# A change to a kernel

A Trainium2 kernel in Tile for eight cores. Each change is traced through the code before it is run; then its result is given, and at the end why.

## The inputs

From the reference program:

~~~python
kernel_name = 'mk_macaron_d1_jaxref_r4_d1dc18'
~~~

The reference program's inputs, by name, type and shape, before any split over the cores:

~~~text
L0_attn_x: bfloat16 [16, 512, 256]
L0_attn_Wq: bfloat16 [256, 256]
L0_attn_bq: bfloat16 [256]
L0_attn_Wk: bfloat16 [256, 256]
L0_attn_bk: bfloat16 [256]
L0_attn_Wv: bfloat16 [256, 256]
L0_attn_bv: bfloat16 [256]
L0_attn_Wo: bfloat16 [256, 256]
L0_attn_bo: bfloat16 [256]
L0_ffn_sim_matrix: bfloat16 [256, 16]
L0_ffn_gates: bfloat16 [16]
L0_ffn_q_proj: bfloat16 [16, 256, 64]
L0_ffn_k_proj: bfloat16 [16, 256, 64]
L0_ffn_v_proj: bfloat16 [16, 256, 64]
L0_ffn_o_proj: bfloat16 [16, 64, 256]
~~~

## The kernel

This version passes the check below. Parts that the changes do not touch are left out, as marked.

~~~python
import math
import concourse.bass as bass
import concourse.tile as tile
from concourse import mybir
from concourse.masks import make_identity, make_causal_mask
F32 = mybir.dt.float32
BF = mybir.dt.bfloat16
I16 = mybir.dt.int16
U16 = mybir.dt.uint16
ACT = mybir.ActivationFunctionType
ALU = mybir.AluOpType
AX = mybir.AxisListType
NCORES = 8
NB = 2
L = 512
C = 256
NE = 16
HD = 64
NH = 16
TOPK = 31
LN2 = math.log(2.0)
SC = 7168.0
BIG = 128.0
LO, HI = 10240.0, 12032.0
MAGIC = 12582912.0
TG = TOPK - 0.5
K1 = SC / ((HI - LO) * 62.0)
K2 = SC / 180.0
def input_shard_spec():
    return {"L0_attn_x": (("core_a", "core_b", "hbm"), None, None)}
def bc(ap, shape):
    return ap.to_broadcast(shape)
def kernel(tc, ins, outs):
    nc = tc.nc
    out = outs[0]
    from contextlib import ExitStack
    with ExitStack() as es:
        es.enter_context(nc.allow_low_precision(reason="bf16 operands"))
        es.enter_context(nc.allow_non_contiguous_dma(reason="small weight loads"))
        K(tc, ins, out, es).run()
class K:
    def __init__(self, tc, ins, out, es):
        self.tc, self.nc, self.ins, self.out = tc, tc.nc, ins, out
        self.const = es.enter_context(tc.tile_pool(name="const", bufs=1))
        self.big = es.enter_context(tc.tile_pool(name="bigsb", bufs=1))
        self.wk = es.enter_context(tc.tile_pool(name="wk", bufs=1))
        self.sm = es.enter_context(tc.tile_pool(name="sm", bufs=2))
        self.ab = es.enter_context(tc.tile_pool(name="ab", bufs=2))
        self.pe = es.enter_context(tc.tile_pool(name="pe", bufs=2, space=bass.MemoryType.PSUM))
        self.pd = es.enter_context(tc.tile_pool(name="pd", bufs=2, space=bass.MemoryType.PSUM))
        self.pm = es.enter_context(tc.tile_pool(name="pmm", bufs=2, space=bass.MemoryType.PSUM))
        self.pf = es.enter_context(tc.tile_pool(name="pf", bufs=2, space=bass.MemoryType.PSUM))
    def pse(self, shape=(128, 512), dt=F32):
        return self.pe.tile(list(shape), dt, tag="pe", name="pe")
    def psd(self, shape=(128, 512), dt=F32):
        return self.pd.tile(list(shape), dt, tag="pd", name="pd")
    def psm(self, shape=(128, 512), dt=F32):
        return self.pm.tile(list(shape), dt, tag="pm", name="pm")
    def psf(self, tag):
        return self.pf.tile([128, 512], F32, tag=tag, name=tag)
    def setup(self):
        nc, ins, const = self.nc, self.ins, self.const
# ... lines 63 to 65 left out
        self.xin = self.ab.tile([128, 8, C], BF, name="xin", tag="MN")
        sim = const.tile([128, 2, NE], BF, name="sim")
        gt = const.tile([1, NE], BF, name="gt")
        self.wqk = const.tile([128, 2, NE, 128], BF, name="wqk")
        self.wv = const.tile([128, 2, NE, HD], BF, name="wv")
        self.wo_e = const.tile([128, 8, C], BF, name="wo_e")
# ... lines 72 to 80 left out
        self.ident = const.tile([128, 128], BF, name="ident")
# ... lines 82 to 85 left out
        self.causal = const.tile([128, 128], BF, name="causal")
        make_causal_mask(nc, self.causal[:], -30000.0)
        wnat = self.ab.tile([128, 4, 2, C], BF, name="wnat", tag="MN")
        bqb = const.tile([128, 4], BF, name="bqb")
        nc.vector.memset(bqb[:], 0.0)
        bvc = const.tile([128, 2], BF, name="bvc")
        bo = const.tile([1, C], BF, name="bo")
# ... lines 93 to 101 left out
        self.X = [self.big.tile([128, 4, C], F32, name=f"X{b}") for b in range(NB)]
        for b in range(NB):
            (nc.vector if b == 0 else nc.gpsimd).tensor_copy(out=self.X[b][:], in_=self.xin[:, b * 4:b * 4 + 4, :])
        self.epsb = const.tile([128, 1], F32, name="epsb")
        nc.vector.memset(self.epsb[:], 1e-5)
        self.nbias = const.tile([128, 1], F32, name="nbias")
        nc.vector.memset(self.nbias[:], 20.0 * LN2)
        self.nbias2 = const.tile([128, 1], F32, name="nbias2")
        nc.vector.memset(self.nbias2[:], 20.0 * LN2 - math.log(16.0))
        self.tiny = const.tile([128, 1], F32, name="tiny")
        nc.vector.memset(self.tiny[:], 1e-18)
        self.flag = const.tile([128, 16], F32, name="flag")
        nc.vector.memset(self.flag[:], 0.0)
        self.dmax = const.tile([128, 16], F32, name="dmax")
        nc.vector.memset(self.dmax[:], 0.0)
        self.iota8 = const.tile([128, 8], F32, name="iota8")
        for i in range(8):
            nc.vector.memset(self.iota8[:, i:i + 1], float(i))
        self.bd = const.tile([128, 128], BF, name="bd")
# ... lines 121 to 123 left out
        self.hm = const.tile([128, 4, 128], BF, name="hm")
# ... lines 125 to 127 left out
        ones = const.tile([128, 128], BF, name="ones")
        nc.vector.memset(ones[:], 1.0)
        self.ones = ones
        self.sel = const.tile([16, 16, 128], BF, name="sel")
        nc.vector.tensor_copy(out=self.sel[:], in_=self.ident[0:16, 0:16].unsqueeze(2).to_broadcast([16, 16, 128]))
        simf = const.tile([128, 2, NE], F32, name="simf")
        nc.vector.tensor_copy(out=simf[:], in_=sim[:])
        simsqf = const.tile([128, 2, NE], F32, name="simsqf")
        nc.vector.tensor_mul(out=simsqf[:], in0=simf[:], in1=simf[:])
        onesf = const.tile([128, 128], F32, name="onesf")
        nc.vector.memset(onesf[:], 1.0)
        ps = self.psm()
        for ct in range(2):
            nc.tensor.matmul(ps[:, 0:NE], onesf[:], simsqf[:, ct, :], start=(ct == 0), stop=(ct == 1))
        ss = const.tile([128, NE], F32, name="ss")
# ... lines 143 to 145 left out
        self.simn = const.tile([128, 2, NE], BF, name="simn")
        nc.vector.tensor_mul(out=self.simn[:], in0=simf[:], in1=ss[:].unsqueeze(1).to_broadcast([128, 2, NE]))
        ps = self.psm()
        nc.tensor.matmul(ps[:, 0:NE], ones[0:1, :], gt[:], start=True, stop=True)
        self.sig = const.tile([128, NE], F32, name="sig")
# ... lines 151 to 154 left out
    def setup_attn(self):
        nc, const = self.nc, self.const
        wnat, bqb, bvc, bo = self.raw
        self.wqT = const.tile([128, 2, 4, 4, 32], BF, name="wqT")
        self.wkT = const.tile([128, 2, 4, 4, 32], BF, name="wkT")
        nc.vector.memset(self.wqT[:], 0.0)
        nc.vector.memset(self.wkT[:], 0.0)
        self.wvT = const.tile([128, 2, C], BF, name="wvT")
        self.woT = const.tile([128, 2, C], BF, name="woT")
# ... lines 164 to 176 left out
        self.bq4 = const.tile([128, 4], F32, name="bq4")
        nc.vector.tensor_scalar_mul(out=self.bq4[:], in0=bqb[:], scalar1=0.25)
        ps = self.psm()
        for ct in range(2):
            nc.tensor.matmul(ps[0:1, 0:C], bvc[:, ct:ct + 1], self.woT[:, ct, :], start=(ct == 0), stop=(ct == 1))
        self.brow = const.tile([1, C], BF, name="brow")
        nc.vector.tensor_add(out=self.brow[:], in0=ps[0:1, 0:C], in1=bo[:])
    def layernorm_T(self, b, want_rn):
        nc = self.nc
        X = self.X[b]
        st = self.sm.tile([128, 4, 6], F32, tag="st", name="st")
        mv = self.sm.tile([128, 4, 2], F32, tag="mv", name="mv")
# ... lines 189 to 191 left out
        lnv = self.sm.tile([128, 4], F32, tag="lnv", name="lnv")
        rstd = self.sm.tile([128, 4], F32, tag="rstd", name="rstd")
# ... lines 194 to 196 left out
        if want_rn:
            u = self.sm.tile([128, 4], F32, tag="u", name="u")
            rn = self.sm.tile([128, 4], F32, tag="rn", name="rn")
# ... lines 200 to 204 left out
        xn = self.wk.tile([128, 4, C], BF, tag="xn", name="xn", bufs=1)
# ... lines 206 to 208 left out
        ps = self.psm((128, 2, L), BF)
# ... lines 210 to 212 left out
        hT = self.wk.tile([128, 2, L], BF, tag="hT", name="hT", bufs=2)
        nc.vector.tensor_copy(out=hT[:], in_=ps[:])
        return hT, rn
    def ffn(self, b, acc=None):
        nc = self.nc
        hT, rn = self.layernorm_T(b, True)
        ps = self.psm()
# ... lines 220 to 224 left out
        def gtile(nm, dt=F32):
            return self.sm.tile(S4, dt, tag=nm, name=nm, bufs=2)
# ... lines 227 to 230 left out
        m8 = self.sm.tile([128, 4, 8], F32, tag="m8", name="m8")
        for t in range(4):
            nc.vector.max(out=m8[:, t, :], in_=lg[:, t, :])
        gm = self.sm.tile([128, 4], F32, tag="gm", name="gm")
        nc.vector.tensor_scalar_max(out=gm[:], in0=m8[:, :, 0], scalar1=0.0)
        inact = self.sm.tile([128, 4], F32, tag="inact", name="inact")
# ... lines 237 to 240 left out
        M = gtile("M")
# ... lines 242 to 247 left out
        sm_ = self.sm.tile([128, 4], F32, tag="sm_", name="sm_")
# ... lines 249 to 255 left out
        rwT = self.wk.tile([16, L], BF, tag="rwT", name="rwT")
        nc.vector.tensor_copy(out=rwT[:], in_=pst[:])
        psqk, psv = [(acc or self.psm)() for _ in range(2)]
        G = {}
        def scale(e):
            rwb = self.wk.tile([128, L], BF, tag="rwb", name="rwb", bufs=2)
            psr = self.pse()
            nc.tensor.matmul(psr[:], self.sel[:, e, :], rwT[:], start=True, stop=True)
            nc.scalar.copy(out=rwb[:], in_=psr[:])
            G[e] = self.wk.tile([128, 2, L], BF, tag="G", name="G", bufs=2)
            nc.vector.tensor_mul(out=G[e][:], in0=hT[:], in1=rwb[:].unsqueeze(1).to_broadcast([128, 2, L]))
        scale(0)
        scale(1)
        for e in range(NE):
            if e + 2 < NE:
                scale(e + 2)
            for ct in range(2):
                first, last = (e == 0 and ct == 0), (e == 15 and ct == 1)
                nc.tensor.matmul(psqk[:], self.wqk[:, ct, e, :], G[e][:, ct, :], start=first, stop=last)
                for t in range(4):
                    nc.tensor.matmul(psv[:, t * HD:(t + 1) * HD], G[e][:, ct, t * 128:(t + 1) * 128], self.wv[:, ct, e, :],
                                     start=(first and t == 0), stop=last, skip_group_check=True)
            if e % 2:
                yield
        qk = self.wk.tile([128, L], BF, tag="qk", name="qk")
        nc.scalar.copy(out=qk[:], in_=psqk[:])
        v2 = self.wk.tile([128, 4, 2, HD], BF, tag="v2", name="v2")
        nc.vector.tensor_copy(out=v2[:], in_=psv[:, 0:256].rearrange("p (t d) -> p t d", d=HD).unsqueeze(2).to_broadcast([128, 4, 2, HD]))
        psk = self.psm()
        nc.tensor.matmul(psk[0:64, :], self.ident[64:128, 64:128], qk[64:128, :], start=True, stop=True)
        kT = self.wk.tile([64, L], BF, tag="kT", name="kT")
        nc.scalar.mul(out=kT[:], in_=psk[0:64, :], mul=0.125)
        PT = self.ab.tile([128, 4, L], BF, tag="D", name="PT", bufs=16)
        for qt in range(4):
            n = (qt + 1) * 128
            pss = self.pse()
            nc.tensor.matmul(pss[:, 0:n], qk[0:64, qt * 128:(qt + 1) * 128], kT[:, 0:n], start=True, stop=False)
            nc.tensor.matmul(pss[:, n - 128:n], self.ident[:], self.causal[:], start=False, stop=True)
            nm = self.sm.tile([128, 1], F32, tag="nm", name="nm")
            nc.vector.tensor_reduce(out=nm[:], in_=pss[:, 0:n], axis=AX.X, op=ALU.max, negate=True)
            P = self.wk.tile([128, L], BF, tag="P", name="P", bufs=2)
            rs = self.sm.tile([128, 1], F32, tag="rs", name="rs")
            nc.scalar.activation(out=P[:, 0:n], in_=pss[:, 0:n], func=ACT.Exp, bias=nm[:], accum_out=rs[:])
            nc.vector.reciprocal(out=rs[:], in_=rs[:])
            nc.vector.tensor_scalar_mul(out=P[:, 0:n], in0=P[:, 0:n], scalar1=rs[:])
            pt = self.psm((128, 4, 128), BF)
            for kt in range(qt + 1):
                nc.tensor.transpose(pt[:, kt, :], P[:, kt * 128:(kt + 1) * 128], self.ident[:])
            nc.vector.tensor_copy(out=PT[:, 0:qt + 1, qt * 128:(qt + 1) * 128], in_=pt[:, 0:qt + 1, :])
            yield
        psa = self.psm()
        for kt in range(4):
            nc.tensor.matmul(psa[:, kt * 128:L], v2[:, kt, :, :].rearrange("p a b -> p (a b)"), PT[:, kt, kt * 128:L],
                             start=(kt == 0), stop=(kt == 3))
        aT = self.wk.tile([128, L], BF, tag="aT", name="aT")
        nc.scalar.copy(out=aT[:], in_=psa[:])
        pso = [(acc or self.psm)() for _ in range(2)]
        mx = {}
        def mix(kt):
            psr = self.pse()
            nc.tensor.matmul(psr[:], self.sel[:].rearrange("p e n -> p (e n)")[:, kt * 256 + 64:kt * 256 + 192], rwT[:], start=True, stop=True)
            rwb2 = self.wk.tile([128, L], BF, tag="rwb", name="rwb2", bufs=2)
            nc.scalar.copy(out=rwb2[:], in_=psr[:])
            mx[kt] = self.wk.tile([128, L], BF, tag="mx", name="mx", bufs=2)
            nc.vector.tensor_mul(out=mx[kt][:], in0=aT[:], in1=rwb2[:])
        mix(0)
        mix(1)
        for kt in range(8):
# ... lines 324 to 333 left out
    def attn_begin(self, b):
        nc = self.nc
        hT, _ = self.layernorm_T(b, False)
        VA = self.wk.tile([128, 4, NH, 17], BF, tag="VA", name="VA", bufs=2)
# ... lines 338 to 346 left out
        hs = self.sm.tile([128, 2], F32, tag="hs", name="hs")
        nc.vector.reduce_sum(out=hs[:], in_=hT[:], axis=AX.X)
        nc.vector.tensor_scalar_mul(out=hs[:], in0=hs[:], scalar1=1.0 / L)
        hC = self.wk.tile([128, 2, L], BF, tag="hC", name="hC", bufs=1)
        for ct in range(2):
            nc.vector.tensor_scalar(out=hC[:, ct, :], in0=hT[:, ct, :], scalar1=hs[:, ct:ct + 1], scalar2=None, op0=ALU.subtract)
        return dict(b=b, hT=hT, hC=hC, VA=VA, P=[])
    def project(self, B):
        nc, wk, hT, hC = self.nc, self.wk, B["hT"], B["hC"]
        QT, KT, cbd = [], [], []
        for g in range(4):
            QT.append(wk.tile([128, L], BF, tag="QT", name="QT", bufs=8))
            KT.append(wk.tile([128, L], BF, tag="KT", name="KT", bufs=8))
            psq = self.psm()
            for ct in range(2):
                nc.tensor.matmul(psq[:], self.wqT[:, ct, g, :, :].rearrange("p a b -> p (a b)"), hT[:, ct, :], start=(ct == 0), stop=(ct == 1))
            nc.scalar.activation(out=QT[g][:], in_=psq[:], func=ACT.Identity, scale=0.25, bias=self.bq4[:, g:g + 1])
            psk = self.psm()
            for ct in range(2):
                nc.tensor.matmul(psk[:], self.wkT[:, ct, g, :, :].rearrange("p a b -> p (a b)"), hC[:, ct, :], start=(ct == 0), stop=(ct == 1))
            nc.vector.tensor_copy(out=KT[g][:], in_=psk[:])
            if g % 2:
                yield
        Kn = self.ab.tile([128, 4, L], BF, tag="D", name="Kn", bufs=16)
        for t in range(4):
            psn = self.psm()
            for ct in range(2):
                nc.tensor.matmul(psn[:], hC[:, ct, t * 128:(t + 1) * 128], self.wkT[:, ct, :, :, :].rearrange("p g a b -> p (g a b)"),
                                 start=(ct == 0), stop=(ct == 1))
            if t % 2:
                nc.scalar.copy(out=Kn[:, t, :], in_=psn[:])
            else:
                nc.vector.tensor_copy(out=Kn[:, t, :], in_=psn[:])
        yield
        for g in range(4):
            psc = self.psm()
            for t in range(4):
                nc.tensor.matmul(psc[:, 0:128], Kn[:, t, g * 128:(g + 1) * 128], Kn[:, t, g * 128:(g + 1) * 128], start=(t == 0), stop=(t == 3))
            cbd.append(wk.tile([128, 128], BF, tag="cbd", name="cbd", bufs=4))
            nc.vector.scalar_tensor_tensor(out=cbd[g][:], in0=psc[:, 0:128], scalar=1.0 / L, in1=self.bd[:], op0=ALU.mult, op1=ALU.mult)
        yield
        for g in range(4):
            psy = self.psm()
            nc.tensor.matmul(psy[:], cbd[g][:], QT[g][:], start=True, stop=True)
            Z = wk.tile([128, L], BF, tag="pj", name="Z", bufs=3)
            nc.vector.tensor_mul(out=Z[:], in0=psy[:], in1=QT[g][:])
            psz = self.psm()
            nc.tensor.matmul(psz[:], self.bd[:], Z[:], start=True, stop=True)
            rs = wk.tile([128, L], BF, tag="pj", name="rsd", bufs=3)
            nc.scalar.activation(out=rs[:], in_=psz[:], func=ACT.Ln, bias=self.tiny[:])
            rsb = wk.tile([128, L], BF, tag="pj", name="rsb", bufs=3)
            nc.scalar.activation(out=rsb[:], in_=rs[:], func=ACT.Exp, scale=-0.5)
            QN = wk.tile([128, L], BF, tag="QN", name="QN", bufs=6)
            nc.vector.tensor_mul(out=QN[:], in0=QT[g][:], in1=rsb[:])
            B["P"].append(dict(QT=QT[g], QN=QN, KT=KT[g]))
            yield
    def per_head(self, Q, qt, tag, bufs):
        t = self.wk.tile([128, 4, 128], BF, tag=tag, name=tag, bufs=bufs)
        self.nc.gpsimd.tensor_tensor(out=t[:], in0=Q[:, qt * 128:(qt + 1) * 128].unsqueeze(1).to_broadcast([128, 4, 128]),
                                     in1=self.hm[:], op=ALU.mult)
        return t
    def s16(self, nm, bufs=2):
        return self.sm.tile([128, 16], F32, tag=nm, name=nm, bufs=bufs)
    def fold(self, fo, base, w, M, first, last):
        n = L // w
        for c in range(n):
            self.nc.tensor.matmul(fo[:, base:base + 4 * w].rearrange("p (t k) -> p t k", t=4), self.ident[:],
                                  M[:, :, c * w:(c + 1) * w], start=(first and c == 0), stop=(last and c == n - 1), skip_group_check=True)
    def gen_score(self, st):
        nc, ts, tt, stt = self.nc, self.ts, self.tt, self.stt
        D = [self.ab.tile([128, 4, L], I16, tag="D", name="D", bufs=16) for _ in range(4)]
        st["D"] = D
        fo = self.psf("fo")
        qt, P = st["qt"], st["B"]["P"]
        for hg in range(4):
            while len(P) <= hg:
                yield
            KT = P[hg]["KT"]
            Qh = self.per_head(P[hg]["QN"], qt, "QNh", 3)
            for j in range(4):
                ps = self.psd()
                nc.tensor.matmul(ps[:], Qh[:, j, :], KT[:], start=True, stop=True)
                nc.scalar.activation(out=D[hg][:, j, :], in_=ps[:], func=ACT.Copy, scale=SC)
            yield
            M = self.ab.tile([128, 4, L], BF, tag="M", name="M", bufs=2)
            ts(out=M[:], in0=D[hg][:], scalar1=LO, scalar2=HI, op0=ALU.max, op1=ALU.min)
            self.fold(fo, hg * 128, 32, M, hg == 0, hg == 3)
            yield
        ta = self.s16("ta")
        nc.vector.reduce_sum(out=ta[:], in_=fo[:].rearrange("p (t k) -> p t k", t=16), axis=AX.X)
        ts(out=ta[:], in0=ta[:], scalar1=K1, scalar2=float(round((LO + HI) / 2 - K1 * (L * LO + TG * (HI - LO))) + MAGIC), op0=ALU.mult, op1=ALU.add)
        ts(out=ta[:], in0=ta[:], scalar1=-MAGIC, scalar2=None, op0=ALU.add)
        st["ta"] = ta
    def narrow(self, st):
        nc, ts, tt, stt = self.nc, self.ts, self.tt, self.stt
        D, ta = st["D"], st["ta"]
        fo = self.psf("fo")
        for j in range(4):
            M = self.ab.tile([128, 4, L], BF, tag="M", name="M", bufs=2)
            for i in range(4):
                k = j * 4 + i
                ts(out=M[:, i, :], in0=D[j][:, i, :], scalar1=ta[:, k:k + 1], scalar2=None, op0=ALU.is_ge)
            self.fold(fo, j * 128, 32, M, j == 0, j == 3)
            if j % 2:
                yield
        ca = self.s16("ca")
        nc.vector.reduce_sum(out=ca[:], in_=fo[:].rearrange("p (t k) -> p t k", t=16), axis=AX.X)
        nb = self.s16("nb")
        stt(out=nb[:], in0=ca[:], scalar=K2, in1=ta[:], op0=ALU.mult, op1=ALU.add)
        ts(out=nb[:], in0=nb[:], scalar1=-1.0, scalar2=float(round(TG * K2) + MAGIC), op0=ALU.mult, op1=ALU.add)
        ts(out=nb[:], in0=nb[:], scalar1=-MAGIC, scalar2=0.5, op0=ALU.add, op1=ALU.add)
        st["nb"] = nb
    def select(self, st):
        nc, ts, tt, stt = self.nc, self.ts, self.tt, self.stt
        D, nb = st["D"], st["nb"]
        acc, dv, sg, of, ix = [self.s16(n) for n in ("acc", "dv", "sg", "of", "ix")]
        m8 = self.sm.tile([128, 16, 8], F32, tag="m8s", name="m8s")
        for k in range(16):
            jk = self.wk.tile([128, L], BF, tag="jk", name="jk", bufs=1)
            nc.scalar.activation(out=jk[:], in_=D[k // 4][:, k % 4, :], func=ACT.Sign, bias=nb[:, k:k + 1], accum_out=acc[:, k:k + 1])
            if k % 8 == 7:
                yield
        for hf in range(2):
            a, d, g, o, x, n = [t[:, 8 * hf:8 * hf + 8] for t in (acc, dv, sg, of, ix, nb)]
            ts(out=g, in0=a, scalar1=2 * TG - L, scalar2=-2.0, op0=ALU.is_ge, op1=ALU.mult)
            ts(out=d, in0=a, scalar1=0.5, scalar2=L / 2 - TG, op0=ALU.mult, op1=ALU.add)
            ts(out=g, in0=g, scalar1=1.0, scalar2=None, op0=ALU.add)
            stt(out=x, in0=d, scalar=-1.0, in1=d, op0=ALU.mult, op1=ALU.max)
            tt(out=o, in0=g, in1=n, op=ALU.mult)
            ts(out=o, in0=o, scalar1=-0.5, scalar2=None, op0=ALU.add)
            for k2 in range(4 * hf, 4 * hf + 4):
                y = self.ab.tile([128, 2, L], I16, tag="y", name="y", bufs=2)
                for i in range(2):
                    k = 2 * k2 + i
                    nc.gpsimd.tensor_scalar(out=y[:, i, :], in0=D[k // 4][:, k % 4, :], scalar1=sg[:, k:k + 1], scalar2=of[:, k:k + 1], op0=ALU.mult, op1=ALU.add)
                    nc.vector.max(out=m8[:, k, :], in_=y[:, i, :].bitcast(U16))
                if k2 % 2:
                    yield
        oh = self.sm.tile([128, 16, 8], F32, tag="oh", name="oh")
        stt(out=oh[:], in0=ix[:].unsqueeze(2).to_broadcast([128, 16, 8]), scalar=-0.5,
            in1=self.iota8[:].unsqueeze(1).to_broadcast([128, 16, 8]), op0=ALU.add, op1=ALU.is_equal)
        tt(out=oh[:], in0=oh[:], in1=m8[:], op=ALU.mult)
        T = self.s16("T")
        nc.vector.reduce_sum(out=T[:], in_=oh[:], axis=AX.X)
        nb = self.s16("nb")
        ts(out=T[:], in0=T[:], scalar1=-65536.0, scalar2=None, op0=ALU.add)
        stt(out=nb[:], in0=of[:], scalar=-1.0, in1=of[:], op0=ALU.mult, op1=ALU.min)
        tt(out=self.flag[:], in0=self.flag[:], in1=T[:], op=ALU.min)
        tt(out=self.flag[:], in0=self.flag[:], in1=nb[:], op=ALU.min)
        tt(out=T[:], in0=T[:], in1=of[:], op=ALU.subtract)
        tt(out=T[:], in0=T[:], in1=sg[:], op=ALU.mult)
        st["T"] = T
    def gen_attend(self, st):
        nc, ts, tt, stt = self.nc, self.ts, self.tt, self.stt
        b, qt, D, T, P, VA = st["B"]["b"], st["qt"], st["D"], st["T"], st["B"]["P"], st["B"]["VA"]
        ctx = self.wk.tile([128, C], BF, tag="ctx", name="ctx", bufs=2)
        for hg in range(4):
            KT = P[hg]["KT"]
            Qh = self.per_head(P[hg]["QT"], qt, "QTh", 2)
            MN = self.ab.tile([128, 4, L], BF, tag="MN", name="MN", bufs=2)
            for j in range(4):
                k = hg * 4 + j
                ts(out=MN[:, j, :], in0=D[hg][:, j, :], scalar1=T[:, k:k + 1], scalar2=-BIG, op0=ALU.is_lt, op1=ALU.mult)
            ET = self.ab.tile([128, 4, L], BF, tag="ET", name="ET", bufs=2)
            for kt in range(4):
                ps = self.pse()
                nc.tensor.matmul(ps[:], KT[:, kt * 128:(kt + 1) * 128], Qh[:].rearrange("p a b -> p (a b)"), start=True, stop=True)
                for j in range(4):
                    nc.tensor.matmul(ps[:, j * 128:(j + 1) * 128], MN[:, j, kt * 128:(kt + 1) * 128], self.ident[:], start=False, stop=True,
                                     skip_group_check=True)
                nc.scalar.activation(out=ET[:, kt, :], in_=ps[:], func=ACT.Exp)
                if kt % 2:
                    yield
            av = self.psm()
            for j in range(4):
                for kt in range(4):
                    nc.tensor.matmul(av[:, j * 17:j * 17 + 17], ET[:, kt, j * 128:(j + 1) * 128], VA[:, kt, hg * 4 + j, :],
                                     start=(kt == 0), stop=(kt == 3))
            avv = av[:, 0:68].rearrange("p (h d) -> p h d", h=4)
            dm = self.dmax[:, hg * 4:hg * 4 + 4]
            tt(out=dm, in0=avv[:, :, 16], in1=dm, op=ALU.max)
            rc = self.sm.tile([128, 4], F32, tag="rc4", name="rc4")
            nc.vector.reciprocal(out=rc[:], in_=avv[:, :, 16])
            nc.vector.tensor_mul(out=ctx[:, hg * 64:hg * 64 + 64].rearrange("p (h d) -> p h d", h=4), in0=avv[:, :, 0:16],
                                 in1=rc[:].unsqueeze(2).to_broadcast([128, 4, 16]))
        yield
        ps = self.psm((128, 2, 128), BF)
        for ct in range(2):
            nc.tensor.transpose(ps[:, ct, :], ctx[:, ct * 128:(ct + 1) * 128], self.ident[:])
        cT = self.wk.tile([128, 2, 128], BF, tag="cTt", name="cTt", bufs=2)
        nc.scalar.copy(out=cT[:], in_=ps[:])
        pso = self.psm((128, C))
        for ct in range(2):
            nc.tensor.matmul(pso[:], cT[:, ct, :], self.woT[:, ct, :], start=(ct == 0), stop=False)
        nc.tensor.matmul(pso[:], self.ones[0:1, :], self.brow[:], start=False, stop=True)
        xs = self.X[b][:, qt, :]
        nc.vector.tensor_add(out=xs, in0=pso[:], in1=xs)
    def ffn_tile(self, b, t, kv, mine):
        nc = self.nc
        X = self.X[b][:, t, :]
        sm, wk = self.sm, self.wk
        def small(nm, n, dt=F32):
            return sm.tile([128, n], dt, tag=nm + "t", name=nm + "t", bufs=2)
        st, mv, lnv, rstd, u, rn = small("st", 6), small("mv", 2), small("lnv", 1), small("rstd", 1), small("u", 1), small("rn", 1)
        nc.vector.bn_stats(out=st[:], in_=X)
        nc.vector.bn_aggr(out=mv[:], in_=st[:])
        nc.scalar.activation(out=lnv[:], in_=mv[:, 1:2], func=ACT.Ln, bias=self.epsb[:])
        nc.scalar.activation(out=rstd[:], in_=lnv[:], func=ACT.Exp, scale=-0.5)
        xn = wk.tile([128, C], BF, tag="xnt", name="xnt")
        nc.vector.tensor_scalar(out=xn[:], in0=X, scalar1=mv[:, 0:1], scalar2=rstd[:], op0=ALU.subtract, op1=ALU.mult)
        nc.vector.tensor_mul(out=u[:], in0=rstd[:], in1=rstd[:])
        nc.vector.tensor_mul(out=u[:], in0=u[:], in1=mv[:, 1:2])
        nc.vector.tensor_scalar_max(out=u[:], in0=u[:], scalar1=1e-24 / 256.0)
        nc.scalar.activation(out=u[:], in_=u[:], func=ACT.Ln, scale=float(2.0 ** 40))
        nc.scalar.activation(out=rn[:], in_=u[:], func=ACT.Exp, scale=-0.5, bias=self.nbias2[:])
        ps = self.psm((128, 2, 128), BF)
        for ct in range(2):
            nc.tensor.transpose(ps[:, ct, :], xn[:, ct * 128:(ct + 1) * 128], self.ident[:])
        hT = wk.tile([128, 2, 128], BF, tag="hTt", name="hTt")
        nc.vector.tensor_copy(out=hT[:], in_=ps[:])
        yield
        ps = self.psm()
        for ct in range(2):
            nc.tensor.matmul(ps[:, 0:NE], hT[:, ct, :], self.simn[:, ct, :], start=(ct == 0), stop=(ct == 1))
        lg, fb, M, ex = small("lg", NE), small("fb", NE), small("M", NE), small("ex", NE)
        m8, gm, inact, s_ = small("m8", 8), small("gm", 1), small("inact", 1), small("s_", 1)
        nc.vector.scalar_tensor_tensor(out=lg[:], in0=ps[:, 0:NE], scalar=rn[:], in1=self.sig[:], op0=ALU.mult, op1=ALU.subtract)
        nc.vector.max(out=m8[:], in_=lg[:])
        nc.vector.tensor_scalar_max(out=gm[:], in0=m8[:, 0:1], scalar1=0.0)
        nc.vector.tensor_single_scalar(out=inact[:], in_=m8[:, 0:1], scalar=0.0, op=ALU.is_le)
        nc.vector.tensor_scalar(out=fb[:], in0=lg[:], scalar1=m8[:, 1:2], scalar2=inact[:], op0=ALU.is_ge, op1=ALU.mult)
        nc.vector.scalar_tensor_tensor(out=M[:], in0=lg[:], scalar=0.0, in1=fb[:], op0=ALU.is_gt, op1=ALU.max)
        nc.vector.tensor_scalar(out=ex[:], in0=lg[:], scalar1=0.0, scalar2=gm[:], op0=ALU.max, op1=ALU.subtract)
        nc.scalar.activation(out=ex[:], in_=ex[:], func=ACT.Exp)
        nc.vector.tensor_mul(out=ex[:], in0=ex[:], in1=M[:])
        nc.vector.reduce_sum(out=s_[:], in_=ex[:], axis=AX.X)
        nc.vector.reciprocal(out=s_[:], in_=s_[:])
        rw = small("rw", NE, BF)
        nc.vector.tensor_scalar_mul(out=rw[:], in0=ex[:], scalar1=s_[:])
        pst = self.psm((16, 128), BF)
        nc.tensor.transpose(pst[:], rw[:], self.ident[:])
        rwT = wk.tile([16, 128], BF, tag="rwTt", name="rwTt")
        nc.vector.tensor_copy(out=rwT[:], in_=pst[:])
        yield
        pq = self.psm()
        G = {}
        def scale(c):
            psr = self.pse((128, 4, 128))
            for i in range(4):
                nc.tensor.matmul(psr[:, i, :], self.sel[:, 4 * c + i, :], rwT[:], start=True, stop=True)
            rwb = wk.tile([128, 4, 128], BF, tag="rwb", name="rwbt", bufs=2)
            nc.scalar.copy(out=rwb[:], in_=psr[:])
            G[c] = wk.tile([128, 2, 4, 128], BF, tag="G", name="Gt", bufs=2)
            nc.vector.tensor_mul(out=G[c][:], in0=hT[:].unsqueeze(2).to_broadcast([128, 2, 4, 128]),
                                 in1=rwb[:].unsqueeze(1).to_broadcast([128, 2, 4, 128]))
        scale(0)
        scale(1)
        for c in range(4):
            if c + 2 < 4:
                scale(c + 2)
            for i in range(4):
                for ct in range(2):
                    e = 4 * c + i
                    first, last = (e == 0 and ct == 0), (e == 15 and ct == 1)
                    nc.tensor.matmul(pq[:, 0:128], self.wqk[:, ct, e, :], G[c][:, ct, i, :], start=first, stop=last, skip_group_check=True)
                    nc.tensor.matmul(pq[:, 128:128 + HD], G[c][:, ct, i, :], self.wv[:, ct, e, :], start=False, stop=last, skip_group_check=True)
            yield
        kT, v2 = kv[0], kv[1]
        qk = wk.tile([128, 128], BF, tag="qkt", name="qkt")
        nc.scalar.copy(out=qk[:], in_=pq[:, 0:128])
        nc.vector.tensor_copy(out=v2[:, t, :, :], in_=pq[:, 128:128 + HD].unsqueeze(1).to_broadcast([128, 2, HD]))
        psk = self.psm()
        nc.tensor.matmul(psk[0:64, 0:128], self.ident[64:128, 64:128], qk[64:128, :], start=True, stop=True)
        nc.scalar.mul(out=kT[:, t * 128:(t + 1) * 128], in_=psk[0:64, 0:128], mul=0.125)
        n = (t + 1) * 128
        pss = self.pse()
        nc.tensor.matmul(pss[:, 0:n], qk[0:64, :], kT[:, 0:n], start=True, stop=False)
        nc.tensor.matmul(pss[:, n - 128:n], self.ident[:], self.causal[:], start=False, stop=True)
        nm, rs = small("nm", 1), small("rs", 1)
        nc.vector.tensor_reduce(out=nm[:], in_=pss[:, 0:n], axis=AX.X, op=ALU.max, negate=True)
        P = wk.tile([128, L], BF, tag="P", name="Pt", bufs=2)
        nc.scalar.activation(out=P[:, 0:n], in_=pss[:, 0:n], func=ACT.Exp, bias=nm[:], accum_out=rs[:])
        nc.vector.reciprocal(out=rs[:], in_=rs[:])
        nc.vector.tensor_scalar_mul(out=P[:, 0:n], in0=P[:, 0:n], scalar1=rs[:])
        pt = self.psm((128, 4, 128), BF)
        for kt in range(t + 1):
            nc.tensor.transpose(pt[:, kt, :], P[:, kt * 128:(kt + 1) * 128], self.ident[:])
        PT = wk.tile([128, 4, 128], BF, tag="PTt", name="PTt")
        nc.vector.tensor_copy(out=PT[:, 0:t + 1, :], in_=pt[:, 0:t + 1, :])
        psa = self.psm()
        for kt in range(t + 1):
            nc.tensor.matmul(psa[:, 0:128], v2[:, kt, :, :].rearrange("p a b -> p (a b)"), PT[:, kt, :], start=(kt == 0), stop=(kt == t))
        aT = wk.tile([128, 128], BF, tag="aTt", name="aTt")
        nc.scalar.copy(out=aT[:], in_=psa[:, 0:128])
        yield
        pso = self.psm((128, C))
        mx = {}
        for c in range(2):
            psr = self.pse((128, 4, 128))
            for i in range(4):
                kt = 4 * c + i
                nc.tensor.matmul(psr[:, i, :], self.sel[:].rearrange("p e n -> p (e n)")[:, kt * 256 + 64:kt * 256 + 192], rwT[:], start=True, stop=True)
            rwb = wk.tile([128, 4, 128], BF, tag="rwb", name="rwb2t", bufs=2)
            nc.scalar.copy(out=rwb[:], in_=psr[:])
            mx[c] = wk.tile([128, 4, 128], BF, tag="mx", name="mxt", bufs=2)
            nc.vector.tensor_mul(out=mx[c][:], in0=aT[:].unsqueeze(1).to_broadcast([128, 4, 128]), in1=rwb[:])
        for kt in range(8):
            nc.tensor.matmul(pso[:], mx[kt // 4][:, kt % 4, :], self.wo_e[:, kt, :], start=(kt == 0), stop=(kt == 7))
        nc.vector.scalar_tensor_tensor(out=mine, in0=pso[:], scalar=0.5, in1=X, op0=ALU.mult, op1=ALU.add)
    def unsafe(self):
        nc, ts, tt = self.nc, self.ts, self.tt
        f = self.sm.tile([128, 2], F32, tag="f", name="f")
        nc.vector.tensor_reduce(out=f[:, 0:1], in_=self.flag[:], axis=AX.X, op=ALU.min)
        nc.vector.tensor_reduce(out=f[:, 1:2], in_=self.dmax[:], axis=AX.X, op=ALU.max)
        ts(out=f[:, 0:1], in0=f[:, 0:1], scalar1=-16383.0, scalar2=None, op0=ALU.is_lt)
        ts(out=f[:, 1:2], in0=f[:, 1:2], scalar1=1e26, scalar2=None, op0=ALU.is_gt)
        fb = self.sm.tile([128, 1], BF, tag="fb1", name="fb1")
        tt(out=fb[:], in0=f[:, 0:1], in1=f[:, 1:2], op=ALU.max)
        fw = self.sm.tile([128, 16], BF, tag="fw", name="fw", bufs=1)
        nc.vector.tensor_copy(out=fw[:], in_=fb[:].to_broadcast([128, 16]))
        fall = self.sm.tile([128, 8, 16], BF, tag="fall", name="fall", bufs=1)
        with self.tc.collective(replica_groups=[list(range(8))], shared_outs=[fall[:]], sems=1) as cc:
            (recv,) = cc.sems
            cc.remote_dma_broadcast_einops(fall[:], fw[:], remote_sem=recv, repeat="R p f -> S p R f")
            cc.wait_inc(recv, 16, acquire=[fall[:]])
        return fall
    def unsafe_register(self, fall, last):
        nc = self.nc
        one = self.sm.tile([128, 1], BF, tag="late", name="late", bufs=1)
        self.ts(out=one[:], in0=last[:, 0:1].bitcast(I16), scalar1=-40000.0, scalar2=None, op0=ALU.is_ge)
        ps = self.psm()
        nc.tensor.matmul(ps[0:1, 0:128], one[:], fall[:].rearrange("p r f -> p (r f)"), start=True, stop=True)
        fm = self.sm.tile([1, 1], F32, tag="fm", name="fm", bufs=1)
        nc.vector.tensor_reduce(out=fm[:], in_=ps[0:1, 0:128], axis=AX.X, op=ALU.max)
        fi = self.sm.tile([1, 1], mybir.dt.int32, tag="fi", name="fi", bufs=1)
        nc.vector.tensor_copy(out=fi[:], in_=fm[:])
        return nc.values_load(fi[0:1, 0:1], min_val=0, max_val=128)
    def attend_exact(self, st):
        nc = self.nc
        g, QT, KT, VA, ctx = st["g"], st["QT"], st["KT"], st["B"]["VA"], st["ctx"]
        av = self.psf("fo")
        for j in range(4):
            r = slice(32 * j, 32 * j + 32)
            for qt in range(4):
                ps = self.psd()
                nc.tensor.matmul(ps[:], QT[r, qt * 128:(qt + 1) * 128], KT[r, :], start=True, stop=True)
                S = self.ab.tile([128, L], F32, tag="D", name="S", bufs=16)
                nc.scalar.copy(out=S[:], in_=ps[:])
                m8 = self.sm.tile([128, 4, 8], F32, tag="sel8", name="sel8", bufs=1)
                S2 = self.ab.tile([128, L], F32, tag="D", name="S2", bufs=16)
# ... lines 697 to 701 left out
                nm = self.sm.tile([128, 1], F32, tag="nm", name="nm")
                nc.vector.tensor_scalar_mul(out=nm[:], in0=m8[:, 0, 0:1], scalar1=-1.0)
                E = self.ab.tile([128, L], BF, tag="M", name="E", bufs=2)
                nc.scalar.activation(out=E[:], in_=S[:], func=ACT.Exp, bias=nm[:])
                EM = self.ab.tile([128, L], BF, tag="MN", name="EM", bufs=2)
# ... lines 707 to 710 left out
                ET = self.ab.tile([128, 4, 128], BF, tag="ET", name="ET", bufs=2)
# ... lines 712 to 716 left out
    def normalise(self, av, g, ctx):
        nc = self.nc
        avv = av[:, 0:272].rearrange("p (t j d) -> p t j d", t=4, j=4)
        rc = self.sm.tile([128, 16], F32, tag="rc", name="rc")
        nc.vector.reciprocal(out=rc[:].rearrange("p (t j) -> p t j", t=4), in_=avv[:, :, :, 16])
        nc.vector.tensor_mul(out=ctx[:, :, 64 * g:64 * g + 64].rearrange("p t (j d) -> p t j d", j=4), in0=avv[:, :, :, 0:16],
                             in1=rc[:].rearrange("p (t j) -> p t j", t=4).unsqueeze(3).to_broadcast([128, 4, 4, 16]))
    def redo(self, drain):
        nc = self.nc
        for b in range(NB):
            x0 = self.ab.tile([128, 4, C], BF, tag="MN", name="x0", bufs=2)
            nc.sync.dma_start(out=x0[:], in_=self.ins["L0_attn_x"][b, :, :].rearrange("(t p) c -> p t c", p=128))
            nc.vector.tensor_copy(out=self.X[b][:], in_=x0[:])
            drain(self.ffn(b))
            B = self.attn_begin(b)
            ctx = self.ab.tile([128, 4, C], BF, tag="D", name="ctxe", bufs=16)
            drain(self.project(B))
            for g in range(4):
                self.attend_exact(dict(g=g, B=B, ctx=ctx, **B["P"][g]))
            self.attn_out(b, ctx)
            drain(self.ffn(b))
            self.gather(b)
    def attn_out(self, b, ctx):
        nc = self.nc
        ps = self.psm((128, 2, L), BF)
# ... lines 742 to 744 left out
        cT = self.wk.tile([128, 2, L], BF, tag="hT", name="cT", bufs=2)
# ... lines 746 to 756 left out
    def gather(self, b):
        mine = self.wk.tile([128, 4, C], BF, tag="xn", name=f"mine{b}", bufs=1)
        self.nc.vector.tensor_copy(out=mine[:], in_=self.X[b][:])
        for t in range(4):
            self.gather_tile(b, t, mine[:, t, :])
    def gather_tile(self, b, t, mine):
        nc, tc = self.nc, self.tc
        ov = self.out.rearrange("(r b) (t p) c -> b t p r c", b=2, p=128)
        every = self.ab.tile([128, 8, C], BF, tag="D", name=f"every{b}{t}", bufs=16)
        with tc.collective(replica_groups=[list(range(8))], shared_outs=[every[:]], sems=1) as cc:
            (recv,) = cc.sems
            cc.remote_dma_broadcast_einops(every[:], mine, remote_sem=recv, repeat="R p f -> S p R f")
            cc.wait_inc(recv, 16, acquire=[every[:]])
        eng = nc.sync if t % 2 == 0 else nc.scalar
        eng.dma_start(out=ov[b, t, :, :, :], in_=every[:])
    def run(self):
        nc = self.nc
        self.ts, self.tt, self.stt = nc.vector.tensor_scalar, nc.vector.tensor_tensor, nc.vector.scalar_tensor_tensor
        self.setup()
        sts = {}
        mine = []
        def drain(*gens):
            gens = list(gens)
            while gens:
                for gn in list(gens):
                    try:
                        next(gn)
                    except StopIteration:
                        gens.remove(gn)
        drain(self.ffn(0))
        self.setup_attn()
        B = {0: self.attn_begin(0)}
        def second():
            yield from self.ffn(1)
            B[1] = self.attn_begin(1)
            yield
            yield from self.project(B[1])
        bg = []
        for it in range(12):
            gens = []
            if it == 0:
                gens.append(self.project(B[0]))
            if it == 1:
                bg = [second()]
            if it == 4:
                drain(*bg)
                bg = []
            if 0 <= it - 2 < 8:
                gens.append(self.select(sts[it - 2]))
            if 0 <= it - 1 < 8:
                gens.append(self.narrow(sts[it - 1]))
            if it < 8:
                sts[it] = dict(qt=it % 4, B=B[it // 4])
                gens.append(self.gen_score(sts[it]))
            if 0 <= it - 3 < 8:
                gens.append(self.gen_attend(sts[it - 3]))
            if it in (4, 8):
                kv = [self.wk.tile([64, L], BF, tag="kTb", name="kTb"), self.wk.tile([128, 4, 2, HD], BF, tag="v2b", name="v2b")]
                mine.append(self.wk.tile([128, 4, C], BF, tag=("xn", "hC")[len(mine)], name=f"minet{it}"))
            if it >= 4:
                gens.append(self.ffn_tile(it // 4 - 1, it % 4, kv, mine[-1][:, it % 4, :]))
            while gens:
                for gn in gens + bg:
                    if next(gn, 1) == 1:
                        (gens if gn in gens else bg).remove(gn)
            if it == 10:
                for k in range(7):
                    self.gather_tile(k // 4, k % 4, mine[k // 4][:, k % 4, :])
                fall = self.unsafe()
        self.gather_tile(1, 3, mine[1][:, 3, :])
        with self.tc.If(self.unsafe_register(fall, mine[1][:, 3, :]) > 0):
            self.redo(drain)
~~~

## The check

Each version is built for the chip and then run in the instruction-level simulator with its race detector on. The run must end, and the outputs must be finite and agree with the reference within bounds. A version can fail by a data race, a semaphore race, a deadlock, NaN or inf, wrong values, a read of memory that it has not written, or a refusal by the build. The simulator fills memory that was never written with NaN and refuses most reads of bytes that still belong to an earlier tile. Tile gives a tile its slot at its first write; tiles of one tag take their slots in the order in which the code first writes them, while other ready work may be reordered; a deadlock over slots is found when the kernel is built.

## Change 1, to the kernel above

~~~diff
--- before.py
+++ after.py
@@ -447,8 +447,7 @@
                 k = j * 4 + i
                 ts(out=M[:, i, :], in0=D[j][:, i, :], scalar1=ta[:, k:k + 1], scalar2=None, op0=ALU.is_ge)
             self.fold(fo, j * 128, 32, M, j == 0, j == 3)
-            if j % 2:
-                yield
+            yield
         ca = self.s16("ca")
         nc.vector.reduce_sum(out=ca[:], in_=fo[:].rearrange("p (t k) -> p t k", t=16), axis=AX.X)
         nb = self.s16("nb")
@@ -464,7 +463,7 @@
         for k in range(16):
             jk = self.wk.tile([128, L], BF, tag="jk", name="jk", bufs=1)
             nc.scalar.activation(out=jk[:], in_=D[k // 4][:, k % 4, :], func=ACT.Sign, bias=nb[:, k:k + 1], accum_out=acc[:, k:k + 1])
-            if k % 8 == 7:
+            if k % 4 == 3:
                 yield
         for hf in range(2):
             a, d, g, o, x, n = [t[:, 8 * hf:8 * hf + 8] for t in (acc, dv, sg, of, ix, nb)]
@@ -496,27 +495,11 @@
         tt(out=T[:], in0=T[:], in1=of[:], op=ALU.subtract)
         tt(out=T[:], in0=T[:], in1=sg[:], op=ALU.mult)
         st["T"] = T
-    def gen_attend(self, st):
+    def gen_attend(self, st, late):
         nc, ts, tt, stt = self.nc, self.ts, self.tt, self.stt
         b, qt, D, T, P, VA = st["B"]["b"], st["qt"], st["D"], st["T"], st["B"]["P"], st["B"]["VA"]
         ctx = self.wk.tile([128, C], BF, tag="ctx", name="ctx", bufs=2)
-        for hg in range(4):
-            KT = P[hg]["KT"]
-            Qh = self.per_head(P[hg]["QT"], qt, "QTh", 2)
-            MN = self.ab.tile([128, 4, L], BF, tag="MN", name="MN", bufs=2)
-            for j in range(4):
-                k = hg * 4 + j
-                ts(out=MN[:, j, :], in0=D[hg][:, j, :], scalar1=T[:, k:k + 1], scalar2=-BIG, op0=ALU.is_lt, op1=ALU.mult)
-            ET = self.ab.tile([128, 4, L], BF, tag="ET", name="ET", bufs=2)
-            for kt in range(4):
-                ps = self.pse()
-                nc.tensor.matmul(ps[:], KT[:, kt * 128:(kt + 1) * 128], Qh[:].rearrange("p a b -> p (a b)"), start=True, stop=True)
-                for j in range(4):
-                    nc.tensor.matmul(ps[:, j * 128:(j + 1) * 128], MN[:, j, kt * 128:(kt + 1) * 128], self.ident[:], start=False, stop=True,
-                                     skip_group_check=True)
-                nc.scalar.activation(out=ET[:, kt, :], in_=ps[:], func=ACT.Exp)
-                if kt % 2:
-                    yield
+        def values(hg, ET):
             av = self.psm()
             for j in range(4):
                 for kt in range(4):
@@ -529,6 +512,27 @@
             nc.vector.reciprocal(out=rc[:], in_=avv[:, :, 16])
             nc.vector.tensor_mul(out=ctx[:, hg * 64:hg * 64 + 64].rearrange("p (h d) -> p h d", h=4), in0=avv[:, :, 0:16],
                                  in1=rc[:].unsqueeze(2).to_broadcast([128, 4, 16]))
+        for hg in range(4):
+            KT = P[hg]["KT"]
+            Qh = self.per_head(P[hg]["QT"], qt, "QTh", 2)
+            MN = self.ab.tile([128, 4, L], BF, tag="MN", name="MN", bufs=2)
+            for j in range(4):
+                k = hg * 4 + j
+                ts(out=MN[:, j, :], in0=D[hg][:, j, :], scalar1=T[:, k:k + 1], scalar2=-BIG, op0=ALU.is_lt, op1=ALU.mult)
+            ET = self.ab.tile([128, 4, L], BF, tag="ET", name="ET", bufs=2)
+            for kt in range(4):
+                ps = self.psd() if late and kt % 2 else self.pse()
+                nc.tensor.matmul(ps[:], KT[:, kt * 128:(kt + 1) * 128], Qh[:].rearrange("p a b -> p (a b)"), start=True, stop=True)
+                for j in range(4):
+                    nc.tensor.matmul(ps[:, j * 128:(j + 1) * 128], MN[:, j, kt * 128:(kt + 1) * 128], self.ident[:], start=False, stop=True,
+                                     skip_group_check=True)
+                nc.scalar.activation(out=ET[:, kt, :], in_=ps[:], func=ACT.Exp)
+                if kt == 1 and hg:
+                    values(hg - 1, prev)
+                if kt % 2:
+                    yield
+            prev = ET
+        values(3, prev)
         yield
         ps = self.psm((128, 2, 128), BF)
         for ct in range(2):
@@ -541,7 +545,7 @@
         nc.tensor.matmul(pso[:], self.ones[0:1, :], self.brow[:], start=False, stop=True)
         xs = self.X[b][:, qt, :]
         nc.vector.tensor_add(out=xs, in0=pso[:], in1=xs)
-    def ffn_tile(self, b, t, kv, mine):
+    def ffn_tile(self, b, t, kv, mine, late):
         nc = self.nc
         X = self.X[b][:, t, :]
         sm, wk = self.sm, self.wk
@@ -552,6 +556,7 @@
         nc.vector.bn_aggr(out=mv[:], in_=st[:])
         nc.scalar.activation(out=lnv[:], in_=mv[:, 1:2], func=ACT.Ln, bias=self.epsb[:])
         nc.scalar.activation(out=rstd[:], in_=lnv[:], func=ACT.Exp, scale=-0.5)
+        yield
         xn = wk.tile([128, C], BF, tag="xnt", name="xnt")
         nc.vector.tensor_scalar(out=xn[:], in0=X, scalar1=mv[:, 0:1], scalar2=rstd[:], op0=ALU.subtract, op1=ALU.mult)
         nc.vector.tensor_mul(out=u[:], in0=rstd[:], in1=rstd[:])
@@ -562,6 +567,7 @@
         ps = self.psm((128, 2, 128), BF)
         for ct in range(2):
             nc.tensor.transpose(ps[:, ct, :], xn[:, ct * 128:(ct + 1) * 128], self.ident[:])
+        yield
         hT = wk.tile([128, 2, 128], BF, tag="hTt", name="hTt")
         nc.vector.tensor_copy(out=hT[:], in_=ps[:])
         yield
@@ -578,6 +584,7 @@
         nc.vector.scalar_tensor_tensor(out=M[:], in0=lg[:], scalar=0.0, in1=fb[:], op0=ALU.is_gt, op1=ALU.max)
         nc.vector.tensor_scalar(out=ex[:], in0=lg[:], scalar1=0.0, scalar2=gm[:], op0=ALU.max, op1=ALU.subtract)
         nc.scalar.activation(out=ex[:], in_=ex[:], func=ACT.Exp)
+        yield
         nc.vector.tensor_mul(out=ex[:], in0=ex[:], in1=M[:])
         nc.vector.reduce_sum(out=s_[:], in_=ex[:], axis=AX.X)
         nc.vector.reciprocal(out=s_[:], in_=s_[:])
@@ -585,10 +592,11 @@
         nc.vector.tensor_scalar_mul(out=rw[:], in0=ex[:], scalar1=s_[:])
         pst = self.psm((16, 128), BF)
         nc.tensor.transpose(pst[:], rw[:], self.ident[:])
+        yield
         rwT = wk.tile([16, 128], BF, tag="rwTt", name="rwTt")
         nc.vector.tensor_copy(out=rwT[:], in_=pst[:])
         yield
-        pq = self.psm()
+        pq = self.psf("fo") if late else self.psm()
         G = {}
         def scale(c):
             psr = self.pse((128, 4, 128))
@@ -612,12 +620,15 @@
                     nc.tensor.matmul(pq[:, 128:128 + HD], G[c][:, ct, i, :], self.wv[:, ct, e, :], start=False, stop=last, skip_group_check=True)
             yield
         kT, v2 = kv[0], kv[1]
+        while kv[2] < t:
+            yield
         qk = wk.tile([128, 128], BF, tag="qkt", name="qkt")
         nc.scalar.copy(out=qk[:], in_=pq[:, 0:128])
         nc.vector.tensor_copy(out=v2[:, t, :, :], in_=pq[:, 128:128 + HD].unsqueeze(1).to_broadcast([128, 2, HD]))
         psk = self.psm()
         nc.tensor.matmul(psk[0:64, 0:128], self.ident[64:128, 64:128], qk[64:128, :], start=True, stop=True)
         nc.scalar.mul(out=kT[:, t * 128:(t + 1) * 128], in_=psk[0:64, 0:128], mul=0.125)
+        kv[2] += 1
         n = (t + 1) * 128
         pss = self.pse()
         nc.tensor.matmul(pss[:, 0:n], qk[0:64, :], kT[:, 0:n], start=True, stop=False)
@@ -628,6 +639,7 @@
         nc.scalar.activation(out=P[:, 0:n], in_=pss[:, 0:n], func=ACT.Exp, bias=nm[:], accum_out=rs[:])
         nc.vector.reciprocal(out=rs[:], in_=rs[:])
         nc.vector.tensor_scalar_mul(out=P[:, 0:n], in0=P[:, 0:n], scalar1=rs[:])
+        yield
         pt = self.psm((128, 4, 128), BF)
         for kt in range(t + 1):
             nc.tensor.transpose(pt[:, kt, :], P[:, kt * 128:(kt + 1) * 128], self.ident[:])
@@ -792,7 +804,7 @@
             yield
             yield from self.project(B[1])
         bg = []
-        for it in range(12):
+        for it in range(8):
             gens = []
             if it == 0:
                 gens.append(self.project(B[0]))
@@ -801,28 +813,46 @@
             if it == 4:
                 drain(*bg)
                 bg = []
-            if 0 <= it - 2 < 8:
+                mine.append(self.wk.tile([128, 4, C], BF, tag="xn", name="mine0"))
+                kv = self.new_kv()
+            if 0 <= it - 2:
                 gens.append(self.select(sts[it - 2]))
-            if 0 <= it - 1 < 8:
+            if 0 <= it - 1:
                 gens.append(self.narrow(sts[it - 1]))
-            if it < 8:
-                sts[it] = dict(qt=it % 4, B=B[it // 4])
-                gens.append(self.gen_score(sts[it]))
-            if 0 <= it - 3 < 8:
-                gens.append(self.gen_attend(sts[it - 3]))
-            if it in (4, 8):
-                kv = [self.wk.tile([64, L], BF, tag="kTb", name="kTb"), self.wk.tile([128, 4, 2, HD], BF, tag="v2b", name="v2b")]
-                mine.append(self.wk.tile([128, 4, C], BF, tag=("xn", "hC")[len(mine)], name=f"minet{it}"))
+            sts[it] = dict(qt=it % 4, B=B[it // 4])
+            gens.append(self.gen_score(sts[it]))
+            if 0 <= it - 3:
+                gens.append(self.gen_attend(sts[it - 3], False))
             if it >= 4:
-                gens.append(self.ffn_tile(it // 4 - 1, it % 4, kv, mine[-1][:, it % 4, :]))
+                gens.append(self.ffn_tile(0, it % 4, kv, mine[0][:, it % 4, :], False))
             while gens:
                 for gn in gens + bg:
                     if next(gn, 1) == 1:
                         (gens if gn in gens else bg).remove(gn)
-            if it == 10:
-                for k in range(7):
-                    self.gather_tile(k // 4, k % 4, mine[k // 4][:, k % 4, :])
-                fall = self.unsafe()
-        self.gather_tile(1, 3, mine[1][:, 3, :])
+        mine.append(self.wk.tile([128, 4, C], BF, tag="hC", name="mine1"))
+        kv = self.new_kv()
+        N, S, A, F = "N", "S", "A", "F"
+        work = [(N, 7, []), (S, 6, []), (A, 5, []), (S, 7, [(N, 7)]), (A, 6, [(S, 6)]), (A, 7, [(S, 7)]), (F, 0, [(N, 7)])]
+        work += [(F, t, [(A, 4 + t), (F, t - 2)]) for t in range(1, 4)]
+        done, on = {(F, -1)}, {}
+        while len(done) <= len(work):
+            for kind, i, need in work:
+                key = (kind, i)
+                if key in done or not all(n in done for n in need):
+                    continue
+                if key not in on:
+                    on[key] = {N: lambda: self.narrow(sts[i]), S: lambda: self.select(sts[i]), A: lambda: self.gen_attend(sts[i], True),
+                               F: lambda: self.ffn_tile(1, i, kv, mine[1][:, i, :], True)}[kind]()
+                if next(on[key], 1) == 1:
+                    done.add(key)
+                    if key == (S, 7):
+                        for t in range(4):
+                            self.gather_tile(0, t, mine[0][:, t, :])
+                    if key == (A, 7):
+                        fall = self.unsafe()
+        for t in range(4):
+            self.gather_tile(1, t, mine[1][:, t, :])
         with self.tc.If(self.unsafe_register(fall, mine[1][:, 3, :]) > 0):
             self.redo(drain)
+    def new_kv(self):
+        return [self.wk.tile([64, L], BF, tag="kTb", name="kTb"), self.wk.tile([128, 4, 2, HD], BF, tag="v2b", name="v2b"), 0]
~~~

### Trace

1. Hunks in order.
 - `narrow`: one yield per `j`. It touches no buffer.
 - `select`: yields at `k % 4 == 3`.
 - `gen_attend(st, late)`: the value product moves into `values(hg, ET)`, called one group late with `prev`. Odd `kt` takes `psd` when late.
 - `ffn_tile(..., late)`: yields added after `rstd`, after the `xn` transposes, after the `ex` Exp, after the `pst` transpose and after `P` is scaled. `pq` comes from `psf("fo")` when late. A counter `kv[2]` is waited on and incremented.
 - `run`: the loop stops at 8. A work list of ten generators (N, S, A, F) then interleaves, with the gathers placed at `(S, 7)`, `(A, 7)` (`unsafe`) and the end.
 - `new_kv`: two tiles plus the integer 0.

2. Does the work list terminate in Python? `done` starts as `{(F, -1)}` and `work` has 7 + 3 = 10 entries. `len(done) <= 10` therefore ends at 11. The lambdas capture `i`, but the chosen one is called in the same statement, so `i` is the right value. Each generator yields None, so `next(..., 1) == 1` marks exhaustion only.

3. Data for the tail: `gen_score` 7, `narrow` 6, `select` 5 and `gen_attend` 4 all end at `it == 7`. Hence `sts[7]["ta"]`, `sts[6]["nb"]` and `sts[5]["T"]` exist. (S,7) needs (N,7), (A,6) needs (S,6), and (A,7) needs (S,7), so no key is missing.

4. Rounds of the `while` loop, counted by nexts.
 - `narrow` has 4 yields, so N7 takes rounds 1 to 5.
 - `select` has 4 + 4 yields, so S6 takes rounds 1 to 9. S7 stands after N7 in the list, so it takes rounds 5 to 13.
 - `gen_attend` has 8 + 1 yields, ten nexts. A5 takes rounds 1 to 10, A6 rounds 9 to 18, A7 rounds 13 to 22.
 - `ffn_tile` has twelve yields apart from the `kv` loop. In order they follow `rstd`, the transposes, `hT`, Exp, `pst`, `rwT`, four passes of `c`, `P`, and `aT`. That makes thirteen nexts.
 - F0 needs (N,7), so it starts in round 5. F1 needs (A,5) and (F,-1), so it starts in round 10. F2 waits for F0 and F3 for F1, so two FFN tiles are open together.

5. `values` in `gen_attend`: `ET` has 2 bufs. Within one generator, group `hg` writes its ET while `prev` is still unread, which makes two live. With A6 and A7 open together, is there a cycle? In round 15, A6's ET for group 3 wants a slot while A6's ET2 and A7's ET0 are held. ET2's readers are the `values(2, prev)` matmuls. They need ET2 and a `pm` bank but not ET3, so they can run ahead as ready work and free the slot. This place alone gives no cycle.

6. Banks: `pe`, `pd`, `pm` and `pf` have 2 each, eight in all. `psd` is idle after `gen_score`, so its late use does not clash. `fo` holds N7's tile until its reduce in round 5, then F0's and F1's `pq`. F2 begins after F0, so at most two are live. In `pq`, the first matmul has `start=True` and the second region has `start=False`. The Trainium skill's PSUM page says `first_mm` clears the bits of the whole bank, so the columns from 128 overwrite first and then accumulate. This is sound.

7. D slots: 16, held by D4 to D7. D4's last reads are in A4, traced at `it == 7`. The four `every` tiles after S7 take those freed slots, each 8·256·2 = 4096 bytes, the same as a D tile.

8. Single-buffer tags in two open FFN tiles. Pool `wk` has `bufs=1`, so the tags `xnt`, `hTt`, `rwTt`, `qkt`, `PTt` and `aTt` have one slot each.
 - `xnt`: F0 reads it in round 6, F1 writes it in round 11. In order.
 - `hTt`: F0's last read is `scale(3)`, its next 8, in round 12. F1 writes its `hT` in its next 3, also round 12, but F1 stands after F0 in the list. In order.
 - `rwTt`: F0 writes it in its next 6, round 10. Its readers are `scale` and also the last section, `nc.tensor.matmul(psr[:, i, :], self.sel[:].rearrange(...)[...], rwT[:], ...)`, which comes after the `aT` yield. That is next 13, round 17.

9. When does F1 first write `rwT`? `nc.vector.tensor_copy(out=rwT[:], in_=pst[:])` is its next 6, in round 15, two rounds before F0's last reads of the same slot are traced. This is not an error by itself: the copy may wait until F0's mix matmuls have run. The question is whether those matmuls can run first.

10. F0's mix matmuls write `psr = self.pse((128, 4, 128))`, tag `pe`, first written in round 17. F1's next 7, in round 16, runs `scale(0)`, `scale(1)` and `scale(2)`. Each takes `psr = self.pse((128, 4, 128))`, first written by a matmul that reads F1's `rwT`. Tiles of tag `pe` are first written in the order of the code. So F1's `scale(0)` psr (round 16) must come before F0's mix psr (round 17).

11. The chain:
 - F0's mix matmul waits its turn in tag `pe` behind F1's `scale(0)` matmul.
 - F1's `scale(0)` matmul reads F1's `rwT`, so it waits for the copy into it.
 - That copy needs the only `rwTt` slot, which F0's `rwT` holds until its last reader.
 - That reader is F0's mix matmul.
 
 The cycle is closed. Reordering other ready work does not open it, since all the links are data, slot or tag order.

12. Could the round count be off by enough to avoid it? F1 trails F0 by five rounds, and F0's `rwT` stays in use from next 6 to next 13, a span of seven. F1's `scale(0)` at its next 7 falls on F0's next 12, before 13. F0's `while kv[2] < t` has `t == 0` and never delays it. A delay there would only widen the overlap. In the passing code only one `ffn_tile` was open at a time, so this tag was never contested. `ffn_tile` is printed here without an omission mark, and its `rwT` line carries no `bufs=`.

13. Remaining places: the `kv[2]` counter orders the `kT`/`v2` columns in trace order, so F1 never reads column 0 before F0's write is traced. `unsafe` runs after A7 in round 22. A5 and A6 ended in rounds 10 and 18, so `flag` and `dmax` are complete in the trace. `mine1` takes tag `hC`, whose last project readers were traced before `it == 4`.

14. Weighing: accumulation, gather placement and the new PSUM sources hold. One fault is certain from the trace order: the `rwTt`/`pe` cycle between F0 and F1. It is met at the build, before any value is computed. The forecast is a deadlock over slots.

Verdict before the run: it deadlocks (chance of passing: 7 in 100).

### Result

The version deadlocked.

~~~text
concourse.bass_interp.DeadlockException: Deadlock detected!
Tile rwTt_7040 (needed by I-7041, InstTensorCopy from kernel.py::597) is waiting for a slot of tag 'rwTt' (without tag= or offset=, a tile's tag is its name) of pool 'wk' (bufs=1); all of that tag's slots are held by rwTt_6573.
If the tiles on a line above must be live at the same time, raise bufs= for their tag or give some of them another tag.
Core 0, ins I-7080, InstMatmult from kernel.py::604 deadlocked waiting for instruction I-7041, InstTensorCopy from kernel.py::597 to complete in instruction I-7080
Core 0, ins I-7081, InstMatmult from kernel.py::604 deadlocked waiting for instruction I-7041, InstTensorCopy from kernel.py::597 to complete in instruction I-7081
Core 0, ins I-7081, InstMatmult from kernel.py::604 deadlocked waiting for instruction I-7080, InstMatmult from kernel.py::604 to start in instruction I-7081
Core 0, ins I-7082, InstMatmult from kernel.py::604 deadlocked waiting for instruction I-7080, InstMatmult from kernel.py::604 to start in instruction I-7082
Core 0, ins I-7083, InstMatmult from kernel.py::604 deadlocked waiting for instruction I-7081, InstMatmu
~~~

## Trying a fix

Step 11 found this: `rwTt_7040` is F1's, `rwTt_6573` F0's, I-7041 the line 597 copy, I-7080 a `scale` matmul; the message is cut. Two live `rwT` tiles need `bufs=2`. F3 likewise writes `hT` in round 24, before F2's `scale(3)` reads in round 25.

~~~diff
--- before.py
+++ after.py
@@ -569,5 +569,5 @@
             nc.tensor.transpose(ps[:, ct, :], xn[:, ct * 128:(ct + 1) * 128], self.ident[:])
         yield
-        hT = wk.tile([128, 2, 128], BF, tag="hTt", name="hTt")
+        hT = wk.tile([128, 2, 128], BF, tag="hTt", name="hTt", bufs=2)
         nc.vector.tensor_copy(out=hT[:], in_=ps[:])
         yield
@@ -594,5 +594,5 @@
         nc.tensor.transpose(pst[:], rw[:], self.ident[:])
         yield
-        rwT = wk.tile([16, 128], BF, tag="rwTt", name="rwTt")
+        rwT = wk.tile([16, 128], BF, tag="rwTt", name="rwTt", bufs=2)
         nc.vector.tensor_copy(out=rwT[:], in_=pst[:])
         yield
~~~

At most two FFN tiles are open, so two slots let F1's copy run without waiting for F0's mix, and F2 starts after F0 ends. The extra space is 256 bytes per partition for `rwTt` and 512 for `hTt`. `xnt`, `qkt`, `PTt` and `aTt` do not overlap in trace order. The remaining risk is a second cycle over `ET`, `pm` or `pe` that the first hid, or a race in the moved gathers; both look unlikely. Chance of passing: 84 in 100.

The patched version passed the check.

The run confirms that the two `bufs=2` edits together pass, so no second slot cycle over `ET`, `pm` or `pe` was hidden; the patched version was not run on a chip. The patch cures the fault and gives up no overlap, only 768 bytes per partition. No run tested either edit alone: the one on `hTt` removes a wait that the round count shows, and its need is not proven.

## Why change 1 failed

The rule that decides the case stands under "The check": tiles of one tag are first written in the order of the code. A single slot whose last reader must take a later place in another tag cannot be handed to a second instance whose own readers come earlier in that tag. Before the change, each iteration drained its one `ffn_tile` before the next was started, which protected the slot.

On a chip. The build stops while the instructions are being ordered, so no program exists and nothing reaches a chip.

The trace in hindsight. The forecast was right. Steps 8 to 11 decided it, by setting F0's last `rwT` readers against F1's copy and F1's `scale`. The message confirms the waiting copy and the held slot; the `pe` link in step 10 rests on the stated order rule, because the printed text is cut off. The patched version keeps the two open FFN tiles and the late `ET` reads, so its pass bears out, for the simulator, steps 5 and 6. Step 8's closing of `hTt` stands by count for F0 and F1, the one pair it compares. It does not carry over to F3, which trails F2 by four rounds (22 against 18). Nothing that reads F3's `hT` is traced before F2's `scale(3)`, so the count shows a wait there and no cycle.

To carry over. When a schedule change lets two instances of one generator overlap, find each single-slot tile's last reader and check whether that reader must wait for its turn in another tag behind a first write of the second instance that itself needs the second instance's tile in that single slot.
